# A change to a kernel

A Trainium2 kernel in raw Bass. Each change is traced through the code before it is run; then its result is given, and at the end why.

## The inputs

From the reference program:

~~~python
kernel_name = 'mk_seq_postln_d2_jaxref_r4_4921a9'
~~~

The reference program's inputs, by name, type and shape:

~~~text
L0_attn_x: float32 [8, 512, 256]
L0_attn_conv_w: float32 [3, 256, 4]
L0_attn_conv_b: float32 [3, 256]
L0_attn_wr_w: float32 [3, 256, 256]
L0_attn_wr_b: float32 [3, 256]
L0_attn_wi_w: float32 [3, 256, 256]
L0_attn_wi_b: float32 [3, 256]
L0_attn_log_a: float32 [3, 256]
L0_attn_wo_w: float32 [3, 256, 256]
L0_attn_norm_w: float32 [3, 256]
L0_attn_norm_out_w: float32 [256]
L0_ffn_Wg: float32 [256, 8]
L0_ffn_W1: float32 [8, 256, 512]
L0_ffn_W2: float32 [8, 512, 256]
L1_attn_Wq: float32 [256, 256]
L1_attn_Wk: float32 [256, 256]
L1_attn_Wv: float32 [256, 256]
L1_attn_rel_table: float32 [511, 16]
L1_attn_gamma: float32 [256]
L1_attn_beta: float32 [256]
L1_ffn_router_w: float32 [256, 16]
L1_ffn_router_b: float32 [16]
L1_ffn_w1: float32 [16, 256, 512]
L1_ffn_b1: float32 [16, 512]
L1_ffn_w2: float32 [16, 512, 256]
L1_ffn_b2: float32 [16, 256]
~~~

## The kernel

This version passes the check below. Parts that the changes do not touch are left out, as marked.

~~~python
from contextlib import ExitStack
import numpy as np
import concourse.bass as bass
from concourse import mybir
F32 = mybir.dt.float32
F32R = mybir.dt.float32r
I32 = mybir.dt.int32
ALU = mybir.AluOpType
ACT = mybir.ActivationFunctionType
AX = mybir.AxisListType
P = 128
B, S, D = 8, 512, 256
T = B * S
TILES = T // P
DC = D // P
BANK = 512
# ... lines 17 to 23 left out
class Stage:
    before = None
    def __init__(self, nc, ctx, tag):
        self.nc, self.ctx, self.tag, self.sems = nc, ctx, tag, []
        self.old, Stage.before = Stage.before, self
        self.held = ExitStack()
        ctx.callback(self.close)
    def close(self):
        if self.old is not None:
            self.old.held.close()
    def clear_old(self, pool):
        if self.old is not None:
            for sem in self.old.sems:
                pool.sem_clear(sem)
    def sb(self, name, shape, dt=F32):
        return self.ctx.enter_context(self.nc.sbuf_tensor(f"{self.tag}_{name}", shape, dt))
    def ps(self, name, shape=(P, BANK), dt=F32):
        return self.ctx.enter_context(self.nc.psum_tensor(f"{self.tag}_{name}", list(shape), dt))
    def sem(self, name):
        sem = self.held.enter_context(self.nc.semaphore(f"{self.tag}_{name}"))
        self.sems.append(sem)
        return sem
    def dge_sem(self, name):
        return self.nc.alloc_semaphore(f"{self.tag}_{name}")
class Chain:
    def __init__(self, eng, sem):
        self.eng, self.sem, self.n = eng, sem, 0
# ... lines 51 to 57 left out
PAD = 4
XCS = 3
def recurrent_layers(nc, xT, gate_w, cols, h_out):
    with ExitStack() as ctx:
        st = Stage(nc, ctx, "rec")
        H = st.sb("H", [P, DC, B, PAD + S])
# ... lines 64 to 72 left out
        I = st.sb("I", shape)
# ... lines 74 to 108 left out
        s_out = st.sem("stored")
        block = ctx.enter_context(nc.Block())
        xv = xT.rearrange("(c p) (b s) -> p c b s", p=P, s=S)
        def where(u):
            return u // PAIRS, u % PAIRS
        @block.sync
        def _(sp):
            for g in range(PAIRS):
                for c in range(DC):
                    sp.dma_start(H[:, c, GB * g:GB * (g + 1), PAD:], xv[:, c, GB * g:GB * (g + 1)]).then_inc(s_x[g], 16)
                if g == 0:
                    sp.dma_start(CV[:].rearrange("p l c k -> p (l c k)"), cols).then_inc(s_cv, 16)
                if g < LAYERS:
                    for m in range(3):
                        sp.dma_start(W[:, g, m], gate_w[g, m].rearrange("(c p) o -> p c o", p=P)).then_inc(s_w[g], 16)
            hv = h_out.rearrange("(c p) (b s) -> p c b s", p=P, s=S)
            for g in range(PAIRS):
                sp.wait_ge(s_norm, DC * GB * ((LAYERS - 1) * PAIRS + g + 1))
                for c in range(DC):
                    sp.dma_start(hv[:, c, GB * g:GB * (g + 1)], H[:, c, GB * g:GB * (g + 1), PAD:]).then_inc(s_out, 16)
            sp.wait_ge(s_out, 16 * DC * PAIRS)
        @block.gpsimd
        def _(pool):
            nc.gpsimd.memset(H[:, :, :, 0:PAD], 0.0).then_inc(s_const, 1)
            nc.gpsimd.memset(M[:, :, :, 0:1], 0.0).then_inc(s_const, 1)
            nc.gpsimd.memset(floor[:], LOG_FLOOR).then_inc(s_const, 1)
            nc.gpsimd.memset(mean_w[:], 1.0 / D).then_inc(s_const, 1)
            nc.gpsimd.memset(eps[:], RMS_EPS).then_inc(s_const, 1)
# ... lines 137 to 281 left out
        def _(dve):
# ... lines 283 to 298 left out
            def decay(u):
# ... lines 300 to 311 left out
                nc.vector.tensor_tensor(RT[u % 2][:], M[:, :, :, 1:], M[:, :, :, 0:S], ALU.subtract).then_inc(s_d, 1)
# ... lines 313 to 356 left out
QT = 4
GROUPS = TILES // QT
T_LAG = 3
def join(nc, tag, x, ys, out, ident, *, yT=None, rms_w=None, affine=None, outT=None, router=None, logits=None, bufs=GROUPS,
         background=()):
    N = bufs
    with ExitStack() as ctx:
        st = Stage(nc, ctx, tag)
        X = [st.sb(f"X{k}", [P, QT, D]) for k in range(N)]
        Y = [st.sb(f"Y{k}", [P, QT, D]) for k in range(N)]
# ... lines 367 to 385 left out
        if router is not None:
            E = router.shape[1]
# ... lines 388 to 407 left out
        s_st = [st.sem(f"z_stored{k}") for k in range(N)]
# ... lines 409 to 412 left out
        block = ctx.enter_context(nc.Block())
        def tokens(a, q):
            return a.rearrange("(j p) d -> p j d", p=P)[:, QT * q:QT * (q + 1), :]
# ... lines 416 to 418 left out
        def _(sp):
            def load(q):
# ... lines 421 to 424 left out
                if q >= N:
                    sp.wait_ge(s_st[q % N], 16 * (q // N))
                    if transposed:
                        sp.wait_ge(s_zt, DC * (q - N + 1))
                sp.dma_start(X[q % N][:], tokens(x, q)).then_inc(s_x[q % N], 16)
                if ys is not None:
                    for dst, y in zip((Y, Y2)[0:len(ys)] if len(ys) > 1 else (Y,), ys):
                        sp.dma_start(dst[q % N][:], tokens(y, q)).then_inc(s_x[q % N], 16)
# ... lines 433 to 446 left out
            for q in range(GROUPS):
# ... lines 448 to 450 left out
                sp.dma_start(tokens(out, q), Y[q % N][:]).then_inc(s_st[q % N], 16)
# ... lines 452 to 454 left out
            for k in range(N):
                sp.wait_ge(s_st[k], 16 * GROUPS // N)
# ... lines 457 to 460 left out
        def _(pool):
            for k, value in enumerate((LN_EPS, RMS_EPS, affine[0] if affine is not None else LN_EPS)):
                nc.gpsimd.memset(eps[:, k:k + 1], value).then_inc(s_eps, 1)
            for dst, src, loaded in background:
                pool.dma_start(dst, src).then_inc(loaded, 16)
            st.clear_old(pool)
            if affine is not None:
                pool.wait_ge(s_w, 16 * weights)
                for q in range(GROUPS):
                    pool.wait_ge(s_x[q % N], loads * (q // N + 1))
                    nc.gpsimd.tensor_tensor(X[q % N][:], X[q % N][:], WB[:, 1:2].to_broadcast([P, QT, D]), ALU.add).then_inc(s_xb, 1)
            if ys is not None and len(ys) > 1:
                for q in range(GROUPS):
                    pool.wait_ge(s_x[q % N], loads * (q // N + 1))
                    nc.gpsimd.tensor_tensor(Y[q % N][:], Y[q % N][:], Y2[q % N][:], ALU.add).then_inc(s_y2, 1)
        @block.tensor
        def _(pe):
            def y_transposes(q):
                pe.wait_ge(s_yt_in[q % 2], 16 * (q // 2 + 1))
                for pair in range(QT // 2):
# ... lines 481 to 483 left out
                    for t in range(2):
                        j = 2 * pair + t
                        for c in range(DC):
                            at = t * D + c * P
# ... lines 488 to 497 left out
            def logit_products(q):
                pe.wait_ge(s_zc, DC * (q + 1))
                for j in range(QT):
                    for c in range(DC):
                        at = (QT * q + j) * E
# ... lines 503 to 515 left out
        def _(act):
# ... lines 517 to 519 left out
            def inverse_root(dst, src, bias, scale, done):
                own.after(nc.scalar.activation(dst, src, ACT.Ln, bias=bias, scale=scale))
                nc.scalar.activation(dst, dst, ACT.Exp, scale=-0.5).then_inc(done, 1)
# ... lines 523 to 541 left out
            def copies(q):
# ... lines 543 to 546 left out
                for c in range(DC):
                    act.wait_ge(s_zt, DC * q + c + 1)
                    nc.scalar.copy(ZT[q % 2][:, c], z_ps[c][:, 0:QT * P]).then_inc(s_zc, 1)
# ... lines 550 to 557 left out
        def _(dve):
            own = Chain(dve, s_dve)
            def moments(src, stat, out, q, done):
                for j in range(QT):
                    own.n += 1
                    nc.vector.bn_stats(stat[:, q % N, j], src[:, j]).then_inc(s_dve, 1)
# ... lines 564 to 577 left out
            def add(q):
# ... lines 579 to 584 left out
                if rms_w is not None:
                    dve.wait_ge(s_rstd1, q + 1)
                    if q >= N:
                        dve.wait_ge(s_st[k], 16 * (q // N))
# ... lines 589 to 624 left out
            if router is not None:
                dve.wait_ge(s_lg, GROUPS)
                nc.vector.tensor_copy(logits[:].rearrange("p j e -> p (j e)"), L_ps[:, 0:TILES * E]).then_inc(s_dve, 1)
def identity(nc, ident, s_zero):
    with nc.Block() as block:
        @block.gpsimd
        def _(pool):
            nc.gpsimd.memset(ident[:], 0.0).then_inc(s_zero, 1)
            pool.wait_ge(s_zero, 1)
            nc.gpsimd.affine_select(out=ident[:], in_=ident[:], compare_op=ALU.not_equal, fill=1.0, base=0,
                                    pattern=[[-1, P]], channel_multiplier=1)
F16 = mybir.dt.float16
SAME = 16
SLOTS_AT_ONCE = 4
# ... lines 639 to 644 left out
        def _(pool):
            nc.gpsimd.iota(C["iota"][:], [[1, C["iota"].shape[1]]], base=0, channel_multiplier=0,
                           allow_small_or_imprecise_dtypes=True)
            nc.gpsimd.iota(C["token"][:], [[P, TILES]], base=1, channel_multiplier=1, allow_small_or_imprecise_dtypes=True)
            nc.gpsimd.memset(C["ones"][:], 1.0).then_inc(s, 1)
            nc.gpsimd.memset(C["below"][:], 1.0).then_inc(s, 1)
            pool.wait_ge(s, 2)
            nc.gpsimd.affine_select(out=C["below"][:], in_=C["below"][:], compare_op=ALU.is_gt, fill=0.0, base=0,
                                    pattern=[[1, P]], channel_multiplier=-1)
            nc.gpsimd.iota(C["iota16"][:], [[1, C["iota16"].shape[1]]], base=0, channel_multiplier=0,
                           allow_small_or_imprecise_dtypes=True)
            nc.gpsimd.memset(C["same"][:], 1.0).then_inc(s, 1)
            pool.wait_ge(s, 3)
            nc.gpsimd.affine_select(out=C["same"][:], in_=C["same"][:], compare_op=ALU.is_ge, fill=0.0, base=0,
                                    pattern=[[-SAME, P // SAME], [0, SAME]], channel_multiplier=1).then_inc(s, 1)
            pool.wait_ge(s, 4)
            nc.gpsimd.affine_select(out=C["same"][:], in_=C["same"][:], compare_op=ALU.is_ge, fill=0.0, base=SAME - 1,
                                    pattern=[[SAME, P // SAME], [0, SAME]], channel_multiplier=-1)
BITS = 30
def route(nc, tag, E, K, C, logits, bias, comb_out, TOK, TE, background=(), zeroed=()):
    NT = slot_tiles(E, K)
    CAP = T // E
    with ExitStack() as ctx:
        st = Stage(nc, ctx, tag)
        big = [P, E, TILES]
        PR = st.sb("PR", big)
        V = st.sb("V", big)
# ... lines 672 to 678 left out
        LB = st.sb("LB", [P, TILES, E])
# ... lines 680 to 720 left out
        if K == 1:
            t_ps = [st.ps(f"t_ps{k}", (P, 2 * P)) for k in range(2)]
# ... lines 723 to 731 left out
        s_set = st.sem("patterns_set")
# ... lines 733 to 748 left out
        s_st = st.sem("weights_stored")
        s_dve = st.sem("dve_chain")
        block = ctx.enter_context(nc.Block())
# ... lines 752 to 756 left out
        def _(sp):
            if bias is not None:
                sp.dma_start(BI[:], bias.partition_broadcast(P)).then_inc(s_b, 16)
            if zeroed:
                sp.wait_ge(s_zeros, 1)
            for out in zeroed:
                for j in range(0, TILES, QT):
                    sp.dma_start(out[j * P:(j + QT) * P, :].rearrange("(j p) d -> p j d", p=P), zeros[:]).then_inc(s_clear, 16)
            sp.wait_ge(s_comb, 1)
            sp.dma_start(comb_out.rearrange("(j p) e -> p j e", p=P), CB[:]).then_inc(s_st, 16)
            sp.wait_ge(s_st, 16)
            if zeroed:
                sp.wait_ge(s_clear, 16 * TILES // QT * len(zeroed))
        @block.gpsimd
        def _(pool):
            if zeroed:
                nc.gpsimd.memset(zeros[:], 0.0).then_inc(s_zeros, 1)
            nc.gpsimd.memset(KEEP[:], 1.0).then_inc(s_set, 1)
            nc.gpsimd.iota(WE[:, :, 0], [[-1, E]], base=E, channel_multiplier=0, allow_small_or_imprecise_dtypes=True).then_inc(s_set, 1)
            nc.gpsimd.memset(onesE[:], 1.0).then_inc(s_set, 1)
            pool.wait_ge(s_set, 1)
            nc.gpsimd.memset(KEEP[:, :, 0:1], 0.0).then_inc(s_set, 1)
            for dst, src, loaded in background:
                pool.dma_start(dst, src).then_inc(loaded, 16)
            st.clear_old(pool)
        @block.scalar
        def _(act):
            act.wait_ge(s_sub, 1)
            nc.scalar.activation(LB[:], LB[:], ACT.Exp).then_inc(s_exp, 1)
            if K > 1:
                for g in range(TURNS):
                    act.wait_ge(s_loh, g + 1)
                    if g >= 2:
                        act.wait_ge(s_free, g - 1)
                    nc.scalar.activation(LTV[g % 2][:], LOH[g % 2][:], ACT.Identity, scale=TV[:, g:g + 1]).then_inc(s_ltv, 1)
        @block.tensor
        def _(pe):
# ... lines 794 to 798 left out
            def ranks(mask):
# ... lines 800 to 802 left out
                nc.tensor.matmul(tot_ps[:, 0:E * TILES], C["ones"][:], flat(mask), start=True, stop=True).then_inc(s_count, 1)
# ... lines 804 to 806 left out
                    mm = nc.tensor.transpose(t_ps[0][:, h * P:(h + 1) * P], PRH[:, h].rearrange("p e j -> p (e j)"), C["ident"][:])
# ... lines 808 to 811 left out
                    nc.tensor.matmul(cnt_ps[:, 0:3], C["same"][:], cnt3[:], start=True, stop=True).then_inc(s_count, 1)
# ... lines 813 to 815 left out
                        mm = nc.tensor.transpose(t_ps[k][:, h * P:(h + 1) * P], mask[:, h * P:(h + 1) * P], C["ident"][:])
# ... lines 817 to 830 left out
        def _(dve):
# ... lines 832 to 850 left out
            dve.wait_ge(s_set, 4)
# ... lines 852 to 854 left out
            if bias is not None:
                dve.wait_ge(s_b, 16)
                after(v.tensor_tensor(LB[:], logits[:], BI[:].unsqueeze(1).to_broadcast([P, TILES, E]), ALU.add))
                src = LB
            else:
                src = logits
            after(v.tensor_reduce(m1[:], src[:], AX.X, ALU.max))
            v.tensor_tensor(LB[:], src[:], m1[:].unsqueeze(2).to_broadcast([P, TILES, E]), ALU.subtract).then_inc(s_sub, 1)
# ... lines 863 to 866 left out
            if K == 1:
# ... lines 868 to 887 left out
                split = lambda t: t[:].rearrange("p e (h j) -> p e h j", h=2)
# ... lines 889 to 905 left out
            else:
# ... lines 907 to 917 left out
                v.tensor_tensor(CB[:], CB[:], m2[:].unsqueeze(2).to_broadcast([P, TILES, E]), ALU.mult).then_inc(s_comb, 1)
# ... lines 919 to 934 left out
            after(v.tensor_tensor(own_end[:], cumt[0:E], C["ident"][0:E, 0:E], ALU.mult))
            after(v.tensor_reduce(end[:], own_end[:], AX.X, ALU.add))
            v.tensor_scalar(past[:], C["iota"][0:E, 0:NT], end[:], None, ALU.is_ge).then_inc(s_past, 1)
            for g in range(TURNS):
                if g >= 2:
                    dve.wait_ge(s_free, g - 1)
                at = slice(g * SLOTS_AT_ONCE, (g + 1) * SLOTS_AT_ONCE)
# ... lines 942 to 945 left out
                if K == 1:
                    after(ins)
                    v.tensor_tensor(LTV[g % 2][:], LOH[g % 2][:], TV[:, at].unsqueeze(2).to_broadcast(low), ALU.mult).then_inc(s_ltv, 1)
# ... lines 949 to 966 left out
def experts(nc, tag, E, K, xe, TOK, TE, W1, W2, w_loaded, ident, outs, biases=None):
    NT = slot_tiles(E, K)
    R = 2 * SLOTS_AT_ONCE
    with ExitStack() as ctx:
        st = Stage(nc, ctx, tag)
# ... lines 972 to 975 left out
        Y = [st.sb(f"Y{r}", [P, D]) for r in range(R)]
# ... lines 977 to 997 left out
        block = ctx.enter_context(nc.Block())
        @block.sync
        def _(sp):
            if biases is not None:
                sp.dma_start(B1[:], biases[0].rearrange("e f -> (e f)").partition_broadcast(P)).then_inc(s_bias, 16)
                sp.dma_start(B2[:], biases[1].rearrange("e f -> (e f)").partition_broadcast(P)).then_inc(s_bias, 16)
# ... lines 1004 to 1037 left out
        def _(pe):
# ... lines 1039 to 1053 left out
            def hidden_transposes(n, r):
                pe.wait_ge(s_h, n + 1)
                wait(pe, s_ht, n - 1)
                for f in range(FC):
                    mm = nc.tensor.transpose(ht_ps[r % 2][:, f * P:(f + 1) * P], HB[r % 2][:, f * P:(f + 1) * P], ident[:])
# ... lines 1059 to 1089 left out
        def _(act):
            act.preload_act_table_set("gelu_and_others")
            def x_copy(n, r):
                act.wait_ge(s_xt_mm, n + 1)
                wait(act, s_h_mm, n - 1)
                nc.scalar.copy(XT[r % 2][:].rearrange("p c t -> p (c t)"), xt_ps[r % 2][:]).then_inc(s_xt, 1)
# ... lines 1096 to 1103 left out
            def gate(n, r, g):
                e = act.value_load(TE[0:1, bass.ds(n, 1)], min_val=0, max_val=E - 1)
                if biases is None:
                    act.wait_ge(s_y_mm, n + 1)
                    wait(act, s_sc[r], g * 16)
                    src = y_ps[r % 2]
                else:
                    act.wait_ge(s_yb, n + 1)
                    src = Y[r]
                nc.scalar.activation(Y[r][:], src[:], ACT.Copy, scale=XG[r][:, bass.ds(e + D, 1)]).then_inc(s_y, 1)
# ... lines 1114 to 1158 left out
            lap(0)
            with dve.Fori(1, NT // R - 1) as g:
                lap(g)
            lap(NT // R - 1, last=True)
H = 16
DH = D // H
KC = S // P
SCALE = float(D) ** -0.5
HG = 4
# ... lines 1168 to 1174 stand in the diff
        X = [st.sb(f"X{k}", [P, DC, S]) for k in range(2)]
        HI = [st.sb(f"HI{k}", [P, 2, DC, S], F32R) for k in range(2)]
        LO = [st.sb(f"LO{k}", [P, 2, DC, S], F32R) for k in range(2)]
        qk_ps = [st.ps(f"qk_ps{k}") for k in range(4)]
        v_ps = [st.ps(f"v_ps{k}") for k in range(2)]
        s_w = st.sem("weights_loaded")
        s_x = [st.sem(f"x_loaded{k}") for k in range(2)]
        s_qk = st.sem("qk_product")
        s_hi = st.sem("high_ready")
        s_lo = st.sem("low_ready")
        s_vmm = st.sem("v_product")
        s_v = st.sem("v_ready")
        s_st = [st.sem(f"qk_stored{k}") for k in range(2)]
        block = ctx.enter_context(nc.Block())
        NP = 2 * DC
        @block.sync
# ... lines 1191 to 1196 stand in the diff
                    for m in range(2):
                        dst = qk[m, part].rearrange("(c p) t -> p c t", p=P)[:, :, b * S:(b + 1) * S]
                        sp.dma_start(dst, tile[b % 2][:, m].bitcast(F32)).then_inc(s_st[b % 2], 16)
            for b in range(B):
                if b >= 2:
                    sp.wait_ge(s_qk, NP * (b - 1))
                    sp.wait_ge(s_vmm, 2 * (b - 1))
                sp.dma_start(X[b % 2][:], xT.rearrange("(c p) t -> p c t", p=P)[:, :, b * S:(b + 1) * S]).then_inc(s_x[b % 2], 16)
                if b >= 1:
                    store(b - 1)
            store(B - 1)
            for k in range(2):
                sp.wait_ge(s_st[k], 64 * B // 2)
        @block.gpsimd
        def _(pool):
            nc.gpsimd.memset(V[:, :, :, DH:VW], 1.0)
            st.clear_old(pool)
        @block.tensor
        def _(pe):
            pe.wait_ge(s_w, 48)
            for b in range(B):
# ... lines 1218 to 1228 left out
                for half in range(2):
                    if b >= 1:
                        pe.wait_ge(s_v, 2 * (b - 1) + half + 1)
                    for j in range(2):
                        at = (2 * half + j) * P
                        for c in range(DC):
                            mm = nc.tensor.matmul(v_ps[half][:, j * D:(j + 1) * D], X[b % 2][:, c, at:at + P], W[:, 2, c],
# ... lines 1236 to 1238 left out
        def _(act):
            for b in range(B):
                if b >= 2:
                    act.wait_ge(s_st[b % 2], 64 * (b // 2))
                for n in range(NP):
                    act.wait_ge(s_qk, NP * b + n + 1)
                    nc.scalar.copy(HI[b % 2][:, n // DC, n % DC], qk_ps[n][:]).then_inc(s_hi, 1)
                for half in range(2):
                    act.wait_ge(s_vmm, 2 * b + half + 1)
                    tile = b * KC + 2 * half
                    nc.scalar.copy(V[:, tile:tile + 2, :, 0:DH],
                                   v_ps[half][:].rearrange("p (j h d) -> p j h d", j=2, h=H)).then_inc(s_v, 1)
        @block.vector
        def _(dve):
            for b in range(B):
                if b >= 2:
                    dve.wait_ge(s_st[b % 2], 64 * (b // 2))
                for n in range(NP):
# ... lines 1257 to 1337 stand in the diff
        K = [st.sb(f"K{k}", [P, 2, S], F32R) for k in range(STACKS)]
        MX = [st.sb(f"MX{k}", [P, KC, 2, 2]) for k in range(2)]
        MS = [st.sb(f"MS{k}", [P, KC, 2, 2, 2], F32R) for k in range(2)]
        MH = [st.sb(f"MH{k}", [2 * HG, S], F32R) for k in range(2)]
        PT = [st.sb(f"PT{k}", [P, HG, KC, S]) for k in range(2)]
# ... lines 1343 to 1349 stand in the diff
        x_ps = st.ps("x_ps")
# ... lines 1351 to 1357 stand in the diff
        s_mt = st.sem("maxima_transposed")
        s_mh = st.sem("maxima_copied")
        s_mr = [st.dge_sem(f"maxima_stacked{k}") for k in range(STACKS)]
        s_stm = st.sem("scores_T")
        s_p = st.sem("weights_ready")
        s_pv = st.sem("group_summed")
        s_ot = st.sem("sums_copied")
        s_otr = st.sem("sums_transposed")
        s_tmp = st.sem("group_scaled")
        s_o = st.sem("group_out")
        s_dve = st.sem("dve_chain")
        s_st = [st.dge_sem(f"stored{k}") for k in range(2)]
        block = ctx.enter_context(nc.Block())
        LOADS = 12 * 16
        PER = H // HG
        PIECES = 2 * KC
        def where(n):
            return n // PER, n % PER
        def load(eng, n):
            b, g = where(n)
            k = n % STACKS
            if n >= STACKS:
                eng.wait_ge(s_stm, 4 * KC * (n - STACKS + 1))
            def rows(m, part, half):
                c0 = (g * HG + 2 * half) * DH
                return qk[m, part, c0:c0 + 2 * DH, b * S:(b + 1) * S].rearrange("(h d) s -> d h s", d=DH)
            for half in range(2):
                for i, (pq, pk) in enumerate(((0, 0), (1, 0), (0, 1))):
                    at = half * HALF + i * DH
                    eng.dma_start(Q[k][at:at + DH].bitcast(F32), rows(0, pq, half)).then_inc(s_ld[k], 16)
# ... lines 1388 to 1406 stand in the diff
                    nc.gpsimd.memset(K[k][at:at + 32].bitcast(F32), -1.0).then_inc(s_set[k], 1)
            def stack_maxima(n):
                k = n % STACKS
                pool.wait_ge(s_mh, n + 1)
                for half in range(2):
                    at = half * HALF + ROW_M
                    pool.dma_start(Q[k][at:at + 2].bitcast(F32), MH[n % 2][half * HG:(half + 1) * HG].bitcast(F32)).then_inc(s_mr[k], 16)
# ... lines 1414 to 1426 stand in the diff
                if n >= 3:
                    add(n - 3)
            st.clear_old(pool)
            for k in range(2):
                pool.wait_ge(s_st[k], 16 * B // 2)
        @block.tensor
        def _(pe):
            def scores(i, qc, half):
                n, p = i // 2, i % 2
                k = n % STACKS
                m = i * KC + qc
                if half == 1:
                    if p == 0 and qc == 0:
                        pe.wait_ge(s_ld[k], LOADS * (n // STACKS + 1))
                    if m >= 2:
                        pe.wait_ge(s_mx, m - 1)
                at = slice(half * HALF, half * HALF + ROW_M)
                mm = nc.tensor.matmul(s_ps[m % 2][:, half], Q[k][at, p, qc * P:(qc + 1) * P], K[k][at, p],
                                      start=True, stop=True)
                if half == 0:
                    mm.then_inc(s_smm, 1)
            def maxima(n):
                pe.wait_ge(s_ms, n + 1)
                if n >= 1:
                    pe.wait_ge(s_mh, n)
                if n >= 4:
                    pe.wait_ge(s_tmp, n - 3)
                for qc in range(KC):
                    mm = nc.tensor.transpose(x_ps[0:2 * HG, qc * P:(qc + 1) * P],
                                             MS[n % 2][:, qc].rearrange("p a b c -> p (a b c)").bitcast(F32), ident[:])
                mm.then_inc(s_mt, 1)
            def scores_T(i, kc, half):
                n, p = i // 2, i % 2
                k = n % STACKS
                if p == 0 and kc == 0 and half == 0:
                    pe.wait_ge(s_mr[k], 32 * (n // STACKS + 1))
                m = 2 * (i * KC + kc) + half
                if m >= 2:
                    pe.wait_ge(s_p, m - 1)
                at = slice(half * HALF, half * HALF + ROW_M + 2)
                nc.tensor.matmul(st_ps[half][:], K[k][at, p, kc * P:(kc + 1) * P], Q[k][at, p],
                                 start=True, stop=True).then_inc(s_stm, 1)
# ... lines 1469 to 1474 stand in the diff
                        pe.wait_ge(s_ot, n)
                for h in range(HG):
                    mm = nc.tensor.matmul(o_ps[32 * h:32 * h + VW, q], V[:, b * KC + kc, g * HG + h], PT[n % 2][:, h, kc, q],
                                          start=(piece == 0), stop=(piece == PIECES - 1))
                if piece == PIECES - 1:
                    mm.then_inc(s_pv, 1)
            def sums_T(n):
                pe.wait_ge(s_ot, n + 1)
                pe.wait_ge(s_mh, min(n + 4, NGROUPS))
                if n >= NGROUPS - 3:
                    pe.wait_ge(s_tmp, n)
# ... lines 1486 to 1498 stand in the diff
                    at = KC * p + slot
                    scores_T(i, slot, 0)
                    if i + LEAD < TWO:
                        scores(i + LEAD, slot, 1)
                    if i + LEAD < TWO:
                        scores(i + LEAD, slot, 0)
                    scores_T(i, slot, 1)
                    if at >= 1 and n >= 1:
                        sums(n - 1, at - 1)
                    if at == PIECES - 1 and n >= 1:
                        sums(n - 1, at)
                    if p == 0 and slot == 1 and n + 1 < NGROUPS:
                        maxima(n + 1)
                    if p == 0 and slot == 3 and n >= 2:
                        sums_T(n - 2)
            for piece in range(PIECES):
                sums(NGROUPS - 1, piece)
                if piece == 1:
# ... lines 1517 to 1519 left out
        def _(act):
            def copy_maxima(n):
                act.wait_ge(s_mt, n + 1)
                if n >= 2:
                    act.wait_ge(s_mr[(n - 2) % STACKS], 32 * ((n - 2) // STACKS + 1))
                nc.scalar.copy(MH[n % 2][:], x_ps[0:2 * HG]).then_inc(s_mh, 1)
            def copy_sums(n):
                act.wait_ge(s_pv, n + 1)
# ... lines 1528 to 1534 stand in the diff
                    act.wait_ge(s_pv, n - 1)
                for kc in range(KC):
                    for half in range(2):
                        act.wait_ge(s_stm, 2 * (i * KC + kc) + half + 1)
                        nc.scalar.activation(PT[n % 2][:, 2 * half + p, kc], st_ps[half][:], ACT.Exp, scale=SCALE).then_inc(s_p, 1)
                    if p == 0 and kc == 0 and n >= 2:
                        copy_sums(n - 2)
                    if p == 0 and kc == 1 and n + 1 < NGROUPS:
                        copy_maxima(n + 1)
# ... lines 1544 to 1546 left out
        def _(dve):
            own = Chain(dve, s_dve)
            def maximum(i, qc):
                n, p = i // 2, i % 2
                if p == 0 and qc == 0 and n >= 2:
                    dve.wait_ge(s_ms, n - 1)
                m = i * KC + qc
                dve.wait_ge(s_smm, m + 1)
                nc.vector.tensor_reduce(MX[n % 2][:, qc, :, p], s_ps[m % 2][:], AX.X, ALU.max).then_inc(s_mx, 1)
            def split(n):
                dve.wait_ge(s_mx, 2 * KC * (n + 1))
                if n >= 2:
                    dve.wait_ge(s_mt, n - 1)
                own.after(nc.vector.tensor_copy(MS[n % 2][:, :, :, 0], MX[n % 2][:]))
                nc.vector.tensor_tensor(MS[n % 2][:, :, :, 1], MX[n % 2][:], MS[n % 2][:, :, :, 0].bitcast(F32),
                                        ALU.subtract).then_inc(s_ms, 1)
            def scale(n):
                dve.wait_ge(s_otr, n + 1)
                if n >= 2:
                    dve.wait_ge(s_o, n - 1)
                x = x_ps[:].rearrange("p (k h w) -> p k h w", k=KC, h=HG)
                own.after(nc.vector.reciprocal(RC[n % 2][:], x[:, :, :, DH:VW]))
                nc.vector.tensor_tensor(TMP[n % 2][:], x[:, :, :, 0:DH], RC[n % 2][:].to_broadcast([P, KC, HG, DH]),
                                        ALU.mult).then_inc(s_tmp, 1)
            for k in range(2):
# ... lines 1572 to 1584 stand in the diff
                    if i + LEAD < TWO:
                        maximum(i + LEAD, slot)
                    if p == 1 and slot == 0 and n >= 2:
                        scale(n - 2)
                if p == 1 and i + LEAD < TWO:
                    split((i + LEAD) // 2)
            scale(NGROUPS - 2)
            scale(NGROUPS - 1)
def expert_loads(W1, W2, w1, w2, E, loaded):
    loads = []
    for e in range(E):
        if W1 is not None:
            loads.append((W1[:, e * W_EXPERT:(e + 1) * W_EXPERT].rearrange("p (c f) -> p c f", c=DC),
                          w1[e].rearrange("(c p) f -> p c f", p=P), loaded))
        if W2 is not None:
            loads.append((W2[:, e * W_EXPERT:(e + 1) * W_EXPERT].rearrange("p (c f) -> p c f", c=FC),
                          w2[e].rearrange("(c p) f -> p c f", p=P), loaded))
    return loads
def two_layers(nc, xT, x, gate_w, cols, norm_out_w, wg0, w1_0, w2_0, wq, wk, wv, rel, gamma, beta,
               router_w, router_b, w1_1, b1, w2_1, b2, out):
    E0, E1, K1 = w1_0.shape[0], w1_1.shape[0], 4
    def dram(name, shape):
        return nc.dram_tensor(name, shape, F32).ap()
    hT = dram("recurrent_T", (D, T))
    x1 = dram("x1", (T, D + E0))
    moe0 = dram("moe0", (T, D))
# ... lines 1611 to 1624 stand in the diff
        NT0, NT1 = slot_tiles(E0, 1), slot_tiles(E1, K1)
        ident = sb(ctx, "ident", [P, P])
        C = {"iota": sb(ctx, "iota", [P, max(NT0, NT1)]), "token": sb(ctx, "token", [P, TILES]),
             "ones": sb(ctx, "ones", [P, P]), "below": sb(ctx, "below", [P, P]),
             "same": sb(ctx, "same", [P, P]), "iota16": sb(ctx, "iota16", [P, NT1], F16), "ident": ident}
        TOK = sb(ctx, "TOK", [P, NT1], I32)
        TE = sb(ctx, "TE", [1, NT1], I32)
        identity(nc, ident, s_ident)
        constants(nc, C, s_patterns)
        recurrent_layers(nc, xT, gate_w, cols, hT)
        with ExitStack() as layer:
            W1, W2 = (sb(layer, f"W{k}_0", [P, E0 * W_EXPERT]) for k in (1, 2))
            logits = sb(layer, "logits0", [P, TILES, E0])
            join(nc, "n0", x, None, x1[:, 0:D], ident, yT=hT, rms_w=norm_out_w, router=wg0, logits=logits)
            route(nc, "r0", E0, 1, C, logits, None, x1[:, D:], TOK[:, 0:NT0], TE[:, 0:NT0],
                  expert_loads(W1, W2, w1_0, w2_0, E0, s_w0))
            experts(nc, "f0", E0, 1, x1, TOK, TE, W1, W2, [(s_w0, 32 * E0)], ident, [moe0])
# ... lines 1642 to 1650 stand in the diff
            join(nc, "n2", x2, [att], x3[:, 0:D], ident, affine=(1e-3, gamma, beta), router=router_w, logits=logits,
                 bufs=GROUPS // 2, background=expert_loads(W1, None, w1_1, w2_1, E1, s_w1))
            route(nc, "r1", E1, K1, C, logits, router_b, x3[:, D:], TOK, TE,
                  expert_loads(None, W2, w1_1, w2_1, E1, s_w1), moe1)
        experts(nc, "f1", E1, K1, x3, TOK, TE, W1, W2, [(s_w1, 32 * E1)], ident, moe1, (b1, b2))
    join(nc, "n3", x3[:, 0:D], moe1, out, None)
    whole.close()
def kernel(**inputs):
    import numpy as _np
# ... lines 1660 to 1665 left out
    x = a["L0_attn_x"].reshape(T, D)
# ... lines 1667 to 1669 left out
    cc = _np.arange(P // H)[:, None, None]
    ra = _np.arange(REL_A)[None, :, None] - 8 * (KC - 1)
    rb = _np.arange(REL_B)[None, None, :] - (H - 1)
    position = _np.clip(S // H * rb + cc - ra + S - 1, 0, table.shape[0] - 1)
    rel = table[position].transpose(0, 3, 1, 2).reshape(P, REL_A, REL_B)
    arrays = {
        "xT": x.T, "x": x, "gate_w": gate_w, "cols": cols.reshape(P, -1), "norm_out_w": a["L0_attn_norm_out_w"],
        "wg0": a["L0_ffn_Wg"], "w1_0": a["L0_ffn_W1"], "w2_0": a["L0_ffn_W2"],
        "wq": a["L1_attn_Wq"], "wk": a["L1_attn_Wk"], "wv": a["L1_attn_Wv"], "rel": rel,
# ... lines 1679 to 1688 left out
    args["out"] = nc.dram_tensor("out", (T, D), F32, kind="ExternalOutput").ap()
    two_layers(nc, **args)
    r = _run(nc, [maps], core_ids=[0])
    return r.results[0]["out"].reshape(B, S, D)
~~~

## The check

Each version is built for the chip and then run in the instruction-level simulator with its race detector on. The run must end, and the outputs must be finite and agree with the reference within bounds. A version can fail by a data race, a semaphore race, a deadlock, NaN or inf, wrong values, a read of memory that it has not written, or a refusal by the build. The simulator fills memory that was never written with NaN and refuses most reads of bytes that still belong to an earlier tile. The race detector takes semaphore waits and drains, with what follows from them, as order. Queue order serves between TensorE's matmuls and transposes, except in the row-tile case below; on another engine it does not order a compute instruction's write after an earlier compute instruction's read, whatever the distance. It also counts as data races, when nothing orders them, two engines on one PSUM bank and 32-partition quadrant, reads included; two matmuls from different row tiles of one tiling mode into one bank and quadrant; and two Pool instructions in which different Q7 cores both read or both write the same 16 partitions, the cores being counted from each operand's start partition. A wait on an engine's compute instruction covers its earlier compute instructions. Most reads of SBUF or PSUM bytes last written under another tensor's name are refused, padding included.

## Change 1, to the kernel above

~~~diff
--- before.py
+++ after.py
@@ -1168,7 +1168,7 @@
 NGROUPS = B * H // HG
 VW = DH + 1
 REL_A, REL_B = S // H + 8 * (KC - 1), 2 * H - 1
-def projections(nc, xT, wq, wk, wv, qk, V):
+def projections(nc, xT, wq, wk, wv, qk, V, rel, G, table_loaded):
     with ExitStack() as ctx:
         st = Stage(nc, ctx, "prj")
         W = st.sb("W", [P, 3, DC, D])
@@ -1191,6 +1191,7 @@
         def _(sp):
             for m, w in enumerate((wq, wk, wv)):
                 sp.dma_start(W[:, m], w.rearrange("(c p) o -> p c o", p=P)).then_inc(s_w, 16)
+            sp.dma_start(G[:], rel).then_inc(table_loaded, 16)
             def store(b):
                 for part, (tile, ready) in enumerate(((HI, s_hi), (LO, s_lo))):
                     sp.wait_ge(ready, NP * (b + 1))
@@ -1257,81 +1258,17 @@
                     dve.wait_ge(s_hi, NP * b + n + 1)
                     nc.vector.tensor_tensor(LO[b % 2][:, n // DC, n % DC], qk_ps[n][:],
                                             HI[b % 2][:, n // DC, n % DC].bitcast(F32), ALU.subtract).then_inc(s_lo, 1)
-def relative_part(nc, rel, V, ident, out, background=()):
-    with ExitStack() as ctx:
-        st = Stage(nc, ctx, "rel")
-        G = st.sb("G", [P, REL_A, REL_B])
-        VB = st.sb("VB", [P, KC, H, B, DH])
-        O = [st.sb(f"O{k}", [P, S]) for k in range(2)]
-        OUT = st.sb("OUT", [P, TILES, D])
-        o_ps = [st.ps(f"o_ps{k}") for k in range(2)]
-        t_ps = [st.ps(f"t_ps{k}") for k in range(2)]
-        s_g = st.sem("table_loaded")
-        s_vb = st.sem("values_ready")
-        s_mm = st.sem("product")
-        s_o = st.sem("product_copied")
-        s_t = st.sem("transposed")
-        s_c = st.sem("tokens_ready")
-        s_st = st.sem("stored")
-        block = ctx.enter_context(nc.Block())
-        @block.sync
-        def _(sp):
-            sp.dma_start(G[:], rel).then_inc(s_g, 16)
-            for half in range(2):
-                sp.wait_ge(s_c, H // 2 * (half + 1))
-                at = slice(half * D // 2, (half + 1) * D // 2)
-                sp.dma_start(out.rearrange("(j p) d -> p j d", p=P)[:, :, at], OUT[:, :, at]).then_inc(s_st, 16)
-            sp.wait_ge(s_st, 32)
-        @block.gpsimd
-        def _(pool):
-            for dst, src, loaded in background:
-                pool.dma_start(dst, src).then_inc(loaded, 16)
-            st.clear_old(pool)
-        @block.tensor
-        def _(pe):
-            pe.wait_ge(s_g, 16)
-            for h in range(H + 1):
-                if h < H:
-                    if h >= 2:
-                        pe.wait_ge(s_o, h - 1)
-                    for kc in range(KC):
-                        a0, b0 = 8 * (KC - 1 - kc), H - 1 - h
-                        if h == 0:
-                            pe.wait_ge(s_vb, kc + 1)
-                        mm = nc.tensor.matmul(o_ps[h % 2][:], VB[:, kc, h].rearrange("p b d -> p (b d)"),
-                                              G[:, a0:a0 + S // H, b0:b0 + H], start=(kc == 0), stop=(kc == KC - 1))
-                    mm.then_inc(s_mm, 1)
-                if h >= 1:
-                    g = h - 1
-                    pe.wait_ge(s_o, g + 1)
-                    if g >= 2:
-                        pe.wait_ge(s_c, g - 1)
-                    for qc in range(KC):
-                        mm = nc.tensor.transpose(t_ps[g % 2][:, qc * P:(qc + 1) * P], O[g % 2][:, qc * P:(qc + 1) * P], ident[:])
-                    mm.then_inc(s_t, 1)
-        @block.scalar
-        def _(act):
-            for h in range(H):
-                act.wait_ge(s_mm, h + 1)
-                if h >= 2:
-                    act.wait_ge(s_t, h - 1)
-                nc.scalar.copy(O[h % 2][:], o_ps[h % 2][:]).then_inc(s_o, 1)
-        @block.vector
-        def _(dve):
-            v = V[:].rearrange("p (b k) h w -> p k h b w", k=KC)
-            for kc in range(KC):
-                nc.vector.tensor_copy(VB[:, kc], v[:, kc, :, :, 0:DH]).then_inc(s_vb, 1)
-            for h in range(H):
-                dve.wait_ge(s_t, h + 1)
-                nc.vector.tensor_copy(OUT[:, :, h * DH:(h + 1) * DH].rearrange("p (b k) d -> p k b d", k=KC),
-                                      t_ps[h % 2][:].rearrange("p (k b d) -> p k b d", k=KC, b=B)).then_inc(s_c, 1)
 STACKS = 4
 HEADS = B * H
 TWO = HEADS // 2
 LEAD = 4
 HALF = P // 2
 ROW_M = 3 * DH
-def attention(nc, qk, V, ident, rel_out, out):
+LEAD_SLOTS = LEAD * KC
+LEAD_HEADS = [[] if h < 4 else [2 * (h - 4), 2 * (h - 4) + 1] if h < 8 else [h] for h in range(H)]
+MAXIMA_HEAD = 11
+VBS = 3
+def attention(nc, qk, V, G, table_loaded, ident, out):
     with ExitStack() as ctx:
         st = Stage(nc, ctx, "att")
         Q = [st.sb(f"Q{k}", [P, 2, S], F32R) for k in range(STACKS)]
@@ -1343,7 +1280,9 @@
         OT = [st.sb(f"OT{k}", [P, S]) for k in range(2)]
         RC = [st.sb(f"RC{k}", [P, KC, HG, 1]) for k in range(2)]
         TMP = [st.sb(f"TMP{k}", [P, KC, HG, DH]) for k in range(2)]
-        OUT = [st.sb(f"OUT{k}", [P, KC, D]) for k in range(2)]
+        VB = [st.sb(f"VB{k}", [P, KC, B, DH]) for k in range(VBS)]
+        O = [st.sb(f"O{k}", [P, S]) for k in range(2)]
+        OUT = st.sb("OUT", [P, TILES, D])
         s_ps = [st.ps(f"s_ps{k}", (P, 2, BANK)) for k in range(2)]
         st_ps = [st.ps(f"st_ps{k}") for k in range(2)]
         o_ps = st.ps("o_ps")
@@ -1351,7 +1290,11 @@
         s_set = [st.sem(f"stack_set{k}") for k in range(STACKS)]
         s_banks = st.sem("banks_set")
         s_ld = [st.sem(f"stack_loaded{k}") for k in range(STACKS)]
-        s_rel = [st.sem(f"rel_loaded{k}") for k in range(2)]
+        s_vb = st.sem("rel_values_ready")
+        s_rmm = st.sem("rel_product")
+        s_ro = st.sem("rel_product_copied")
+        s_rt = st.sem("rel_transposed")
+        s_c = st.sem("rel_tokens_ready")
         s_smm = st.sem("scores")
         s_mx = st.sem("maximum_ready")
         s_ms = st.sem("maxima_split")
@@ -1388,19 +1331,22 @@
                     eng.dma_start(K[k][at:at + DH].bitcast(F32), rows(1, pk, half)).then_inc(s_ld[k], 16)
         def tokens(a, b):
             return a.rearrange("(j p) d -> p j d", p=P)[:, KC * b:KC * (b + 1), :]
+        v = V[:, :, :, 0:DH].rearrange("p (b k) h d -> p k h b d", k=KC)
+        def values(pool, h):
+            if h >= VBS:
+                pool.wait_ge(s_rmm, h - VBS + 1)
+            nc.gpsimd.tensor_copy(VB[h % VBS][:], v[:, :, h]).then_inc(s_vb, 1)
         @block.sync
         def _(sp):
             for n in range(NGROUPS):
                 if n < STACKS:
                     sp.wait_ge(s_set[n], 2)
                 load(sp, n)
-                b, g = where(n)
-                if g == 2:
-                    if b >= 2:
-                        sp.wait_ge(s_st[b % 2], 16 * (b // 2))
-                    sp.dma_start(OUT[b % 2][:], tokens(rel_out, b)).then_inc(s_rel[b % 2], 16)
         @block.gpsimd
         def _(pool):
+            for h in range(VBS):
+                values(pool, h)
+            pool.wait_ge(s_vb, VBS)
             for k in range(2, STACKS):
                 for half in range(2):
                     at = half * HALF + 32
@@ -1414,13 +1360,17 @@
             def add(n):
                 b, g = where(n)
                 pool.wait_ge(s_tmp, n + 1)
-                if g == 0:
-                    pool.wait_ge(s_rel[b % 2], 16 * (b // 2 + 1))
-                o = OUT[b % 2][:, :, g * HG * DH:(g + 1) * HG * DH]
+                if n == 0:
+                    pool.wait_ge(s_c, H)
+                o = OUT[:, KC * b:KC * (b + 1), g * HG * DH:(g + 1) * HG * DH]
                 nc.gpsimd.tensor_tensor(o, o, TMP[n % 2][:].rearrange("p k h d -> p k (h d)"), ALU.add).then_inc(s_o, 1)
                 if g == PER - 1:
                     pool.wait_ge(s_o, n + 1)
-                    pool.dma_start(tokens(out, b), OUT[b % 2][:]).then_inc(s_st[b % 2], 16)
+                    pool.dma_start(tokens(out, b), OUT[:, KC * b:KC * (b + 1)]).then_inc(s_st[b % 2], 16)
+            for k in range(2, STACKS):
+                pool.wait_ge(s_set[k], 2)
+            for h in range(VBS, H):
+                values(pool, h)
             for n in range(NGROUPS + 3):
                 if n < NGROUPS:
                     stack_maxima(n)
@@ -1469,6 +1419,8 @@
             def sums(n, piece):
                 b, g = where(n)
                 kc, q = piece // 2, slice(piece % 2 * (S // 2), (piece % 2 + 1) * (S // 2))
+                if n == 0 and piece == 0:
+                    pe.wait_ge(s_banks, 2)
                 if piece == 0:
                     pe.wait_ge(s_p, 4 * KC * (n + 1))
                     if n >= 1:
@@ -1486,13 +1438,34 @@
                 for qc in range(KC):
                     mm = nc.tensor.transpose(x_ps[:, qc * P:(qc + 1) * P], OT[n % 2][:, qc * P:(qc + 1) * P], ident[:])
                 mm.then_inc(s_otr, 1)
-            pe.wait_ge(s_banks, 2)
-            for i in range(LEAD):
+            def rel_product(h):
+                if h >= 2:
+                    pe.wait_ge(s_ro, h - 1)
+                pe.wait_ge(s_vb, h + 1)
+                for kc in range(KC):
+                    a0, b0 = 8 * (KC - 1 - kc), H - 1 - h
+                    mm = nc.tensor.matmul(st_ps[h % 2][:], VB[h % VBS][:, kc].rearrange("p b d -> p (b d)"), G[:, a0:a0 + S // H, b0:b0 + H],
+                                          start=(kc == 0), stop=(kc == KC - 1))
+                mm.then_inc(s_rmm, 1)
+            def rel_transposes(h):
+                pe.wait_ge(s_ro, h + 1)
+                if h >= 1:
+                    pe.wait_ge(s_c, h)
                 for qc in range(KC):
+                    mm = nc.tensor.transpose(o_ps[:, qc * P:(qc + 1) * P], O[h % 2][:, qc * P:(qc + 1) * P], ident[:])
+                mm.then_inc(s_rt, 1)
+            pe.wait_ge(table_loaded, 16)
+            for h in range(H):
+                rel_product(h)
+                for m in LEAD_HEADS[h]:
                     for half in (1, 0):
-                        scores(i, qc, half)
-                    if i == 2 and qc == 1:
-                        maxima(0)
+                        scores(m // KC, m % KC, half)
+                if h == MAXIMA_HEAD:
+                    pe.wait_ge(s_banks, 1)
+                    maxima(0)
+                if h >= 1:
+                    rel_transposes(h - 1)
+            rel_transposes(H - 1)
             for i in range(TWO):
                 n, p = i // 2, i % 2
                 for slot in range(KC):
@@ -1528,7 +1501,13 @@
                 if n >= 2:
                     act.wait_ge(s_otr, n - 1)
                 nc.scalar.copy(OT[n % 2][:], o_ps[:]).then_inc(s_ot, 1)
-            copy_maxima(0)
+            for h in range(H):
+                act.wait_ge(s_rmm, h + 1)
+                if h >= 2:
+                    act.wait_ge(s_rt, h - 1)
+                nc.scalar.copy(O[h % 2][:], st_ps[h % 2][:]).then_inc(s_ro, 1)
+                if h == MAXIMA_HEAD:
+                    copy_maxima(0)
             for i in range(TWO):
                 n, p = i // 2, i % 2
                 if p == 0 and n >= 2:
@@ -1572,13 +1551,21 @@
                 for half in range(2):
                     at = half * HALF + 32
                     nc.vector.memset(K[k][at:at + 32].bitcast(F32), -1.0).then_inc(s_set[k], 1)
+            def rel_tokens(h):
+                dve.wait_ge(s_rt, h + 1)
+                nc.vector.tensor_copy(OUT[:, :, h * DH:(h + 1) * DH].rearrange("p (b k) d -> p k b d", k=KC),
+                                      o_ps[:].rearrange("p (k b d) -> p k b d", k=KC, b=B)).then_inc(s_c, 1)
+            nc.vector.memset(x_ps[:], 0.0).then_inc(s_banks, 1)
+            for h in range(H):
+                for m in LEAD_HEADS[h]:
+                    maximum(m // KC, m % KC)
+                    if m % (2 * KC) == 2 * KC - 1:
+                        split(m // (2 * KC))
+                if h >= 1:
+                    rel_tokens(h - 1)
+            rel_tokens(H - 1)
+            dve.wait_ge(s_c, H)
             nc.vector.memset(o_ps[:], 0.0).then_inc(s_banks, 1)
-            nc.vector.memset(x_ps[:], 0.0).then_inc(s_banks, 1)
-            for i in range(LEAD):
-                for qc in range(KC):
-                    maximum(i, qc)
-                if i % 2 == 1:
-                    split(i // 2)
             for i in range(TWO):
                 n, p = i // 2, i % 2
                 for slot in range(KC):
@@ -1611,14 +1598,13 @@
     x2 = dram("x2", (T, D))
     x2T = dram("x2_T", (D, T))
     qk = dram("qk_pairs", (2, 2, D, T))
-    att_rel = dram("attention_bias_part", (T, D))
     att = dram("attention", (T, D))
     x3 = dram("x3", (T, D + E1))
     moe1 = [dram(f"moe1_{k}", (T, D)) for k in range(2)]
     Stage.before = None
     whole = ExitStack()
-    s_ident, s_patterns, s_w0, s_w1 = (whole.enter_context(nc.semaphore(name)) for name in (
-        "ident_zeroed", "patterns_set", "experts0_loaded", "experts1_loaded"))
+    s_ident, s_patterns, s_w0, s_w1, s_table = (whole.enter_context(nc.semaphore(name)) for name in (
+        "ident_zeroed", "patterns_set", "experts0_loaded", "experts1_loaded", "table_loaded"))
     with ExitStack() as ctx:
         def sb(c, name, shape, dt=F32):
             return c.enter_context(nc.sbuf_tensor(name, shape, dt))
@@ -1642,9 +1628,9 @@
         join(nc, "n1", x1[:, 0:D], [moe0], x2, ident, outT=x2T)
         with ExitStack() as layer:
             V = sb(layer, "V", [P, TILES, H, VW])
-            projections(nc, x2T, wq, wk, wv, qk, V)
-            relative_part(nc, rel, V, ident, att_rel)
-            attention(nc, qk, V, ident, att_rel, att)
+            G = sb(layer, "G", [P, REL_A, REL_B])
+            projections(nc, x2T, wq, wk, wv, qk, V, rel, G, s_table)
+            attention(nc, qk, V, G, s_table, ident, att)
         W1, W2 = (sb(ctx, f"W{k}_1", [P, E1 * W_EXPERT]) for k in (1, 2))
         with ExitStack() as layer:
             logits = sb(layer, "logits1", [P, TILES, E1])
~~~

### Trace

1. The hunks, in order.
- `projections` gains `rel, G, table_loaded`; SP loads G there, +16 on `table_loaded`.
- `relative_part` goes, with its Block, banks and semaphores. New constants: `LEAD_SLOTS`, `LEAD_HEADS`, `MAXIMA_HEAD` = 11, `VBS` = 3.
- `attention`: three VB slots, two O slots, OUT becomes [P, 32, 256]; `s_rel` goes; `s_vb, s_rmm, s_ro, s_rt, s_c` come.
- Pool: `values(h)`, two kinds of new self-wait, `add` on the resident OUT.
- SP: the `rel_out` load and its `s_st` wait go.
- PE: `rel_product` into `st_ps`, `rel_transposes` into `o_ps`, lead scores interleaved, `s_banks` wait split.
- ACT: O copies, `copy_maxima(0)` moved to h = 11.
- DVE: `rel_tokens`; `x_ps` memset first, `o_ps` memset after the relative part.
- `two_layers`: G and `s_table` allocated, `att_rel` dropped.

2. Space. V is 32·16·17·4 = 34816 bytes per partition and G is 56·31·4 = 6944. Q and K take 32768, PT 65536, MH, OT and O 12288, TMP 2048, VB 6144, OUT 32768, and MX, MS and RC about 512. The sum is 193824. The resident constants add roughly 4 to 5 KB. That leaves well over 5 KiB below about 208 KiB. PSUM is `s_ps` 4 banks, `st_ps` 2, `o_ps` 1, `x_ps` 1: eight, as the Trainium skill's PSUM page allows.

3. Is G present when PE reads it? `sp.dma_start(G[:], rel).then_inc(table_loaded, 16)` has no wait in projections, but PE runs `pe.wait_ge(table_loaded, 16)` before the first product. `s_table` lives in `whole`, outside any Stage's clear list, and has this one increment. G lies in `layer`, so prj's end does not free it. Slices: a0 goes up to 24, 24+32 = 56; b0 goes from 15 down to 0, 15+16 = 31. Both fit.

4. `values`. `v[:, :, h]` has dims p, k, b, d, matching VB's [P, 4, 8, 16]; both are SBUF, so Pool may do it. V was filled by ACT in the preceding Block. VB reuse: h = 3 waits `s_rmm` ≥ 1 (product 0), h = 9 waits 7 (products 0..6; slot 0 last held head 6), h = 15 waits 13 (product 12). Each time PE has finished with the slot. PE waits `s_vb` ≥ h+1 before reading.

5. Could Pool's new copies clash with its memsets across Q7 cores? A copy starting at partition 0 has core 2 write partitions 32..47, while `K[k][at:at + 32]` with at = 32 has core 0 write them. Between copies 0..2 and the memsets stands `pool.wait_ge(s_vb, VBS)`. Between the memsets and copy 3 stand `pool.wait_ge(s_set[k], 2)` for k = 2, 3. Among the memsets, the same partitions go to the same cores. Both edges are closed.

6. `st_ps` rotation. Product h writes bank h%2. For h ≥ 2, `s_ro` ≥ h−1 means copy h−2 has read that bank. h = 2 needs 1, h = 9 needs 8, h = 15 needs 14. At the hand-over, `scores_T(0, 0, 0)` and `(0, 0, 1)` have no `s_p` wait since m < 2. Does ACT still read bank 1 for head 15? `rel_transposes(H - 1)` waits `s_ro` ≥ 16 earlier in PE's stream, so all copies are complete. The change of row tiling in this bank is separated by the same wait.

7. O and `o_ps`. ACT's copy h waits `s_rt` ≥ h−1, so transposes h−2 have read O[h%2]. `rel_transposes(h)` waits `s_ro` ≥ h+1 and, from h = 1, `s_c` ≥ h, so DVE has read transposes h−1 out of the bank. `rel_tokens(h)` waits `s_rt` ≥ h+1. The four transposes cover all 512 columns.

8. The late memset of `o_ps`: DVE waits `s_c` ≥ 16 on its own reads before the write, which orders write after read. PE meets `pe.wait_ge(s_banks, 2)` at sums(0, 0), before any accumulation there. Are bits left set by the transposes harmful to piece 1, which has start=False? Piece 0's start clears the whole bank in each quadrant h, so piece 1's upper columns overwrite. The PSUM page states that zero region. All four quadrants get such a matmul.

9. `x_ps`: the memset is DVE's first `s_banks` increment, the `o_ps` one the second, in one engine's order. PE's `s_banks` ≥ 1 before maxima(0) can be met only by the `x_ps` memset first. No other reader precedes it.

10. Lead list. Heads 4..7 give slots (0,1), (2,3), (4,5), (6,7); heads 8..15 give 8..15: sixteen, equal to LEAD·KC. DVE's list is the same. Slot m ≥ 2 waits `s_mx` ≥ m−1: slot 2 at head 5 waits 1, which DVE supplies at its head 4. Slot 15 waits 14, supplied at head 14. `split(0)` follows slot 7, `split(1)` follows slot 15.

11. Does anything cycle? At PE h = 7, transposes 6 need `s_c` ≥ 6, from DVE's iteration 6. DVE iteration 7 takes slots 6 and 7, already issued before those transposes, then waits `s_rt` ≥ 7. At h = 11, PE issues product 11 and slot 11, then maxima(0), needing `s_ms` ≥ 1 from DVE's head 7. ACT's copy 11 needs `s_rmm` 12 and `s_rt` 10; transposes 9 ran at PE h = 10. ACT's `copy_maxima(0)` then needs only `s_mt` 1. PE goes on to transposes 10, which need `s_ro` 11. Product 12 needs `s_ro` 11. At h = 15, transposes 14 need `s_ro` 15 and `s_c` 14, both reachable. Pool needs `s_rmm` 13 for its last copy; only later does it reach `stack_maxima(0)`. Loads 0..3 wait only on `s_set`; Pool's memsets come after three unblocked copies. No loop closes.

12. OUT. DVE fills all 32 tiles, 16 columns per head. Pool waits `s_c` ≥ H at n = 0 before its first add, so later adds are covered. The removed `s_st` wait guarded slot reuse of the old OUT; each batch now has its own four tiles, so nothing is overwritten. Each store follows `pool.wait_ge(s_o, n + 1)`. Several stores may share `s_st[k]` in flight, but the only wait is for the total 64, which needs all four.

13. The removed Block also cleared prj's semaphores; now `st.clear_old(pool)` in attention does it, after the prj Block has ended, with `table_loaded` not among them. SP's loads of `qk` follow SP's own final `s_st` waits in projections. OUT, VB, O and `x_ps` are each fully written under their own names before being read.

14. Weighing. No fault was found. The riskiest new access is the first `scores_T` pair on `st_ps`, which has no `s_p` wait; `pe.wait_ge(s_ro, h + 1)` in the last `rel_transposes` closes it. Second is the Pool core mix, closed by the `s_vb` and `s_set` waits. The forecast is a pass, with the remaining doubt in hidden lines and space.

Verdict before the run: it passes the check (chance of passing: 88 in 100).

### Result

The version passed the check. It also gave the right result on a Trainium2 chip.

## Why change 1 passed

A near version failed with a data race:

~~~text
RaceCondition: Serialization hazard (Pool instruction with Q7 core 2 writing SBUF partitions 32-47 then Pool instruction with Q7 core 0 writing SBUF partitions 32-47): the earlier instruction is Pool instruction #140 and engine Pool is only synchronized with Pool instructions through #137 when the current instruction issues; two Q7 cores both reading, or both writing, the same 16 SBUF partitions at the same time can corrupt data and hang the Pool engine (seen on trn2 hardware). Make the Pool engine wait for the earlier instruction's completion before it issues the current one.
Earlier instruction:
[cut]
~~~

From that version to this one:

~~~diff
--- before.py
+++ after.py
@@ -1347,4 +1347,5 @@
             for h in range(VBS):
                 values(pool, h)
+            pool.wait_ge(s_vb, VBS)
             for k in range(2, STACKS):
                 for half in range(2):
@@ -1367,4 +1368,6 @@
                     pool.wait_ge(s_o, n + 1)
                     pool.dma_start(tokens(out, b), OUT[:, KC * b:KC * (b + 1)]).then_inc(s_st[b % 2], 16)
+            for k in range(2, STACKS):
+                pool.wait_ge(s_set[k], 2)
             for h in range(VBS, H):
                 values(pool, h)
~~~

The weak place is Pool's own queue. `values` runs `tensor_copy(VB[h % VBS][:], ...)` from partition 0, so core 2 handles partitions 32-47. The memset of `K[k][at:at + 32]` with at = 32 starts at partition 32, so core 0 handles the same ones. The deciding rule comes from the message: two Q7 cores both writing the same 16 partitions need a completion wait between the instructions, and the hazard is real on trn2. The Trainium skill's GPSIMD page adds that consecutive Pool instructions are no barrier between cores.

Here `pool.wait_ge(s_vb, VBS)` makes Pool wait for copies 0, 1 and 2 before the first memset. The near version lacked it. Its message has core 2 writing, then core 0, on 32-47, with Pool synchronized only through #137 when #140 is the earlier instruction. The pair is likely the last of those copies and the first memset, since only that order puts core 2 first.

The other added lines, `for k in range(2, STACKS)` with `pool.wait_ge(s_set[k], 2)`, guard the reverse order, memset then copy 3. That order alone was not run. With both edges in place, every later compute instruction printed for Pool starts at partition 0.

The trace in hindsight. The forecast was right. Step 5 decided it: it named core 2 of the copies against core 0 of the memsets on 32..47 and quoted both closing waits. One statement in step 10 is false: "Slot 15 waits 14, supplied at head 14". The 14th `s_mx` increment is slot 13's maximum, which DVE does at head 13; the order still holds. Step 14 put the `st_ps` hand-over first and the core mix second, while the near run shows the core mix as what fails without its line. In step 2, "roughly 4 to 5 KB" of constants rests on `slot_tiles`, which is left out. The pass settles that the space fits.

To carry over. When a change adds Pool compute instructions whose operands start at another partition than neighbouring Pool instructions do, map each one's Q7 cores from its start partition and look for a completion wait in both directions wherever different cores write the same 16 partitions.
